# A change to a kernel

A Trainium2 kernel in raw Bass for eight cores. Each change is traced through the code before it is run; then its result is given, and at the end why.

## The inputs

From the reference program:

~~~python
kernel_name = 'mk_seq_postln_d1_jaxref_2048_ff2b0a'
def setup_inputs(seed: int = 0):
    np.random.seed(seed)
    _w = jnp.asarray
    def _L0_attn_setup():
        import jax, jax.numpy as jnp
        import numpy as np
        H = 16
        KVH = 4
        D = 128
        HID = 2048
        EPS = 1e-06
        GROUPS = H // KVH
        def elu_plus_one(x):
            return jax.nn.elu(x) + 1.0
        def _repeat_kv(x, b, s):
            x = x.reshape(b, s, KVH, 1, D)
            x = jnp.broadcast_to(x, (b, s, KVH, GROUPS, D))
            return x.reshape(b, s, H * D)
        def _split_heads(x, b, s, nh):
            return x.reshape(b, s, nh, D).transpose(0, 2, 1, 3)
        key = jax.random.key(seed)
        ks = jax.random.split(key, 8)
        s = 0.02
        return {'hidden_states': jax.random.normal(ks[0], (2, 4096, HID), jnp.float32), 'Wq': jax.random.normal(ks[1], (H * D, HID), jnp.float32) * s, 'bq': jnp.zeros((H * D,), jnp.float32), 'Wk': jax.random.normal(ks[2], (KVH * D, HID), jnp.float32) * s, 'bk': jnp.zeros((KVH * D,), jnp.float32), 'Wv': jax.random.normal(ks[3], (KVH * D, HID), jnp.float32) * s, 'bv': jnp.zeros((KVH * D,), jnp.float32), 'Wo': jax.random.normal(ks[4], (HID, H * D), jnp.float32) * s}
    _L0_attn_in = _L0_attn_setup()
    def _L0_ffn_setup():
        import jax, jax.numpy as jnp
        import numpy as np
        D_MODEL = 2048
        D_FF = 8192
        def absmean_quant(w):
            scale = jnp.mean(jnp.abs(w))
            mask = (jnp.abs(w) >= scale * 0.7).astype(w.dtype)
            return jnp.sign(w) * mask
        key = jax.random.key(seed)
        k_x, k_w1, k_w2 = jax.random.split(key, 3)
        x = jax.random.normal(k_x, (4, 4096, D_MODEL), dtype=jnp.float32)
        w1 = jax.random.normal(k_w1, (D_FF, D_MODEL), dtype=jnp.float32)
        b1 = jnp.zeros((D_FF,), dtype=jnp.float32)
        w2 = jax.random.normal(k_w2, (D_MODEL, D_FF), dtype=jnp.float32)
        b2 = jnp.zeros((D_MODEL,), dtype=jnp.float32)
        return {'x': x, 'w1': w1, 'b1': b1, 'w2': w2, 'b2': b2}
    _L0_ffn_in = _L0_ffn_setup()
    _d = {
        "L0_attn_hidden_states": _L0_attn_in["hidden_states"],
        "L0_attn_Wq": _L0_attn_in["Wq"],
        "L0_attn_bq": _L0_attn_in["bq"],
        "L0_attn_Wk": _L0_attn_in["Wk"],
        "L0_attn_bk": _L0_attn_in["bk"],
        "L0_attn_Wv": _L0_attn_in["Wv"],
        "L0_attn_bv": _L0_attn_in["bv"],
        "L0_attn_Wo": _L0_attn_in["Wo"],
        "L0_ffn_w1": _L0_ffn_in["w1"],
        "L0_ffn_b1": _L0_ffn_in["b1"],
        "L0_ffn_w2": _L0_ffn_in["w2"],
        "L0_ffn_b2": _L0_ffn_in["b2"],
    }
    _x0 = _d["L0_attn_hidden_states"]
    _d["L0_attn_hidden_states"] = jax.random.normal(jax.random.fold_in(jax.random.key(seed), 1), (4, 4096, 2048), dtype=_x0.dtype)
    del _x0
    return _d
~~~

## The kernel

This version passes the check below. Parts that the changes do not touch are left out, as marked.

~~~python
import contextlib
import numpy as np
import concourse.bass as bass
import concourse.mybir as mybir
from concourse.bass_utils import run_bass_kernel_spmd
F32 = mybir.dt.float32
BF16 = mybir.dt.bfloat16
FP8 = mybir.dt.float8e4
AF = mybir.ActivationFunctionType
ALU = mybir.AluOpType
EPS_ATTN = 1e-6
EPS_LN = 1e-5
# ... lines 13 to 16 left out
KB = 1024
# ... lines 18 to 29 left out
NU = 64
# ... lines 31 to 53 left out
WO_BANK = [7, 1, 2, 0]
CL_BANK = [[3, 1, 2, 0], [4, 7, 5, 6], [0, 1, 2, 3], [4, 5, 6, 7]]
F2_BANK = [[4, 5, 6, 7], [0, 1, 2, 3]]
THR1_ITEM = 30
# ... lines 58 to 64 stand in the diff
    es = contextlib.ExitStack()
    def din(name, shape):
        return nc.dram_tensor(name, shape, F32, kind="ExternalInput").ap()
    xb = din("xb", [8, 4, 128, 2048])
    xres = din("xres", [16, 128, 2048])
    wkh = din("wkh", [4, 128, 2048])
# ... lines 71 to 75 left out
    bq = din("bq", [128, 16])
    bk = din("bk", [128, 512])
    bv = din("bv", [128, 512])
    b1 = din("b1", [128, 64])
# ... lines 80 to 95 stand in the diff
    mbf, mbb, mb8 = MB.ap(), MB.bitcast(BF16).ap(), MB.bitcast(FP8).ap()
    mcf, mcb, mc8 = MC.ap(), MC.bitcast(BF16).ap(), MC.bitcast(FP8).ap()
    ident = nc.alloc_sbuf_tensor("ident", [128, 128], BF16).ap()
    kvsb = nc.alloc_sbuf_tensor("kvsb", [128, 512], BF16).ap()
    ksrep = nc.alloc_sbuf_tensor("ksrep", [128, 512], BF16).ap()
    bq_sb = nc.alloc_sbuf_tensor("bq_sb", [128, 16], F32).ap()
    bq1_sb = nc.alloc_sbuf_tensor("bq1_sb", [128, 16], F32).ap()
    b1_sb = nc.alloc_sbuf_tensor("b1_sb", [128, 64], F32).ap()
    stats = nc.alloc_sbuf_tensor("stats", [128, 8 * 24], F32).ap()
# ... lines 105 to 110 stand in the diff
    c_eps_ln = nc.alloc_sbuf_tensor("c_eps_ln", [128, 1], F32).ap()
    PBt = [nc.alloc_psum_tensor(f"PB{i}", [128, 512], F32) for i in range(8)]
    PB = [t.ap() for t in PBt]
# ... lines 114 to 118 left out
    def x_quarter(blk, q):
        base = r3 if blk < 4 else r1
        o = (blk % 4) * 8192 + q * 2048
        return base[:, o:o + 2048]
# ... lines 123 to 126 left out
    def stage(j):
        return maf[:, j * 2048:(j + 1) * 2048] if j < 2 else mbf[:, 0:2048]
# ... lines 129 to 131 left out
    bk1bc, bvbc = mbf[:, 2048:2560], mbf[:, 2560:3072]
# ... lines 133 to 171 left out
        base, o = (rw, 0) if g < 2 else (r1, 0)
        o += ic * 1024 + (g % 2) * 512
        return base[:, o:o + 512]
    def wo_pair(half, pr):
        base, o = (rw, 0) if half == 0 else (r1, 0)
# ... lines 177 to 184 left out
    def zt(i):
        return mcf[:, 2048 + (i % 2) * 512: 2048 + (i % 2 + 1) * 512]
    def w2q_sb(s, g, q):
        if s == 0 and g == 0 and q < W2_PRE:
# ... lines 189 to 194 stand in the diff
        o = (j % 2) * 5120 + i * 1024
        return rw8[:, o:o + 1024]
# ... lines 197 to 199 left out
    def xsum(P, i):
        o = (P * 3 + i) * 4096
        return r1[:, o:o + 4096]
    def tq(u, i):
# ... lines 204 to 212 stand in the diff
    def hid(fc, half):
        if half == 0:
            o = (24576 + fc * 512) if fc < 12 else (fc - 12) * 512 if fc < 60 else 30720 + (fc - 60) * 512
            return r1[:, o:o + 512]
        if fc < 32:
            return rw[:, fc * 512:(fc + 1) * 512]
        return r3[:, 16384 + (fc - 32) * 512: 16384 + (fc - 31) * 512]
    def hid_rows(a, b, half):
# ... lines 221 to 229 stand in the diff
        return stats[:, (c % 8) * 24:(c % 8 + 1) * 24]
    def sem(name):
# ... lines 232 to 240 stand in the diff
    d_wq = sems("d_wq", 3)
    d_wo = sems("d_wo", 2)
    d_yi, d_y, d_x1 = sems("d_yi", 3), sems("d_y", 3), sems("d_x1_", 3)
    d_w2s = sems("d_w2s", 2)
# ... lines 245 to 253 stand in the diff
    (v_init, v_kb, v_sk, v_sv, v_kvev, v_m, v_sq, v_at, v_y, v_bn, v_ag, v_x1, v_xb, v_thr,
     v_b, v_w1, v_w2, v_z, v_bz, v_ln, v_lt, v_bs, v_q, v_wk) = [
        sem(n) for n in ("v_init", "v_kb", "v_sk", "v_sv", "v_kvev", "v_m", "v_sq", "v_at", "v_y",
                         "v_bn", "v_ag", "v_x1", "v_xb", "v_thr", "v_b", "v_w1", "v_w2", "v_z",
                         "v_bz", "v_ln", "v_lt", "v_bs", "v_q", "v_wk")]
    a_e, a_abs, a_eq, a_l, a_r, a_x1T, a_ls, a_rs, a_h, a_c, a_ls2, a_rs2 = [
        sem(n) for n in ("a_e", "a_abs", "a_eq", "a_l", "a_r", "a_x1T", "a_ls", "a_rs", "a_h",
                         "a_c", "a_ls2", "a_rs2")]
    p_id, p_b2, p_bs, p_q = [sem(n) for n in ("p_id", "p_b2", "p_bs", "p_q")]
    M1, M4, M5, M6, M7, M2, M3 = range(1, 8)
    def n_m(u, i):
        return 7 * (u - NU_CL) + i
    C1, C4, C5 = 1, 2, 3
    def n_c(u, i):
        return 3 * (u - NU_CL) + i
    VF1, VF2, VH1, VF, VC21, VH2, VC12, VC22 = range(1, 9)
    def n_q(u, i):
        return 8 * (u - NU_CL) + i
# ... lines 272 to 274 left out
    def n_hs(j):
        return 16 * (j + 1)
    Q5, Q1, Q6, Q7, Q2 = range(1, 6)
    def n_qs(j, i):
        return 5 * (j - NU_CL // 2) + i
# ... lines 280 to 299 left out
    def w2_signal(r):
        return d_s7 if r < W2_PRE else (d_st[0], d_st[1], d_mc)[(r - W2_PRE) % 3]
    def w2_load_no(r):
        if r < W2_PRE:
# ... lines 304 to 323 stand in the diff
            e.dma_start(out=stage(w_slot(i)), in_=w_tile(i)).then_inc(d_st[w_slot(i)], 16)
        for i in range(NW_ATT):
            load_w(i)
# ... lines 327 to 365 left out
        for u in range(NU):
# ... lines 367 to 369 left out
            if u + 2 in PRE2_QUAD:
                load_w2(PRE2_QUAD.index(u + 2))
            if 5 + u < NFC and u >= 1:
                load_w1(4 + u)
        load_w1(NFC - 1)
# ... lines 375 to 431 stand in the diff
        e.memset(ident, 1.0).then_inc(p_id)
        e.wait_ge(p_id, 1)
        e.affine_select(ident, ident, pattern=[[-1, 128]], compare_op=ALU.is_equal, fill=0.0,
                        base=0, channel_multiplier=1).then_inc(p_id)
        for blk in range(1, 8):
            for q in range(4):
                e.dma_start(out=x_quarter(blk, q), in_=xb[blk, q]).then_inc(
# ... lines 439 to 470 left out
        def sum_block(j, i):
            a11, a12 = w_half_block(2 * j, 0), w_half_block(2 * j, 1)
            a21, a22 = w_half_block(2 * j + 1, 0), w_half_block(2 * j + 1, 1)
# ... lines 474 to 478 left out
            else:
# ... lines 480 to 483 left out
                e.tensor_tensor(w_sum(j, k), x, y, op, saturate=False).then_inc(p_q)
        for i in (Q5, Q1, Q6, Q7, Q2):
            sum_block(2, i)
        for u in range(NU_CL, NU):
            j, P = u // 2, u % 2
# ... lines 489 to 543 stand in the diff
            e.wait_ge(v_sv, sc + 1)
            for h in range(4):
                ins = e.matmul(PB[4 + h][:, 0:129], sk_sb(sc)[:, h * 128:(h + 1) * 128],
                               sv_sb(sc)[:, h * 129:(h + 1) * 129],
                               start=(sc == 0), stop=(sc == NSC - 1))
            ins.then_inc(t_kv)
        def quarter(blk, q, w, done):
            for c in range(4):
                if q == 0 and w is wv_sb:
                    e.wait_ge(v_kb, 4 * blk + c + 1)
                elif q == 0 and blk == 1:
                    e.wait_ge(v_sv, c + 1)
                for dc in range(4 * q, 4 * q + 4):
                    ins = e.matmul(PB[c], x_oth(blk, dc)[:, c * 128:(c + 1) * 128], w(dc),
# ... lines 558 to 571 stand in the diff
            quarter(0, q, wv_sb, t_v)
        for q in range(4):
            e.wait_ge(d_xq[q], 16)
# ... lines 575 to 578 left out
        for sc in range(8, NSC):
            blk, cc = sc // 4, sc % 4
# ... lines 581 to 689 left out
        for u in range(NU_CL, NU):
# ... lines 691 to 727 left out
            else:
                e.wait_ge(v_q, n_q(u - 1, VH1))
            product(u, M7, w_sum(j, 3), xsum(P, 2))
            if P == 0:
                e.wait_ge(p_q, n_qs(j, Q2))
            if not first:
                e.wait_ge(v_q, n_q(u - 1, VF))
            product(u, M2, w_sum(j, 4), xblk(P, 0, 0))
# ... lines 736 to 787 stand in the diff
        e.memset(c_eps_at, EPS_ATTN).then_inc(v_init)
        e.memset(c_eps_ln, EPS_LN).then_inc(v_init)
# ... lines 790 to 801 stand in the diff
            if 4 <= sc < 8:
                e.wait_ge(v_sk, sc - 3)
            elif sc >= 10:
                e.wait_ge(v_sk, sc - 1)
            e.tensor_tensor(kb1(sc), PB[bank], bk1bc, ALU.add).then_inc(v_kb)
# ... lines 807 to 966 left out
        for P in range(2):
# ... lines 968 to 1004 left out
        def evict_z(s, g, c):
            i = s * 32 + g * 8 + c
            e.wait_ge(t_z, i + 1)
            e.wait_ge(d_zt[i % 2], 16 * (i // 2 + 1))
            e.tensor_tensor(zt(i), PB[F2_BANK[c // 4][c % 4]], zt(i), ALU.add).then_inc(v_z)
            e.wait_ge(v_z, i + 1)
            e.bn_stats(st(c, g), zt(i)).then_inc(v_bz)
        def aggregate(s):
            e.wait_ge(v_bz, 32 * (s + 1))
            e.wait_ge(a_rs, NCH)
            for c in range(8):
                e.bn_aggr(mv[:, 2 * c:2 * c + 2], st_all(c)).then_inc(v_lt)
        for q in range(W2_PRE, 16):
# ... lines 1018 to 1027 stand in the diff
                for q in range(12, 16):
                    tern_w2(g + 1, q)
                for c in range(4):
# ... lines 1031 to 1065 stand in the diff
            e.wait_ge(d_st[j], N_W[i])
            e.activation(stage(j), stage(j), AF.Abs, accum_out=wsum[:, i:i + 1]).then_inc(a_abs)
# ... lines 1068 to 1072 left out
        for sc in range(NSC):
# ... lines 1074 to 1076 left out
            e.activation(ek(sc), kb1(sc), AF.Exp, bias=c_none).then_inc(a_e)
            for i in w_behind_kv(sc):
                abs_tile(i)
        def inverse(m):
# ... lines 1081 to 1083 left out
            else:
                e.wait_ge(v_sk, NSC)
# ... lines 1086 to 1092 stand in the diff
            if n >= 2:
                e.wait_ge(v_sq, n - 1)
            e.activation(eq(n), PB[n % 3], AF.Exp, bias=bq_sb[:, ic:ic + 1]).then_inc(a_eq)
# ... lines 1096 to 1127 left out
        def rstd_all():
            e.wait_ge(v_lt, 8)
            e.wait_ge(v_x1, NCH)
            e.activation(lnv, mv.rearrange("p (c two) -> p c two", two=2)[:, :, 1], AF.Ln,
                         bias=c_eps_ln).then_inc(a_ls2)
            e.wait_ge(a_ls2, 1)
            e.activation(rstd, lnv, AF.Exp, scale=-0.5).then_inc(a_rs2)
        def load_x1r(s, g, c):
            i = s * 32 + g * 8 + c
            if i == 0:
                for j in range(3):
                    e.wait_ge(d_x1[j], 16 * (6 if j == 0 else 5))
                e.wait_ge(v_thr, N_THR[2])
            if i >= 2:
                e.wait_ge(d_zs[i % 2], n_zst(i - 2))
                e.wait_ge(v_bz, i - 1)
            e.dma_start(out=zt(i), in_=x1s[s * 8 + c, :, g * 512:(g + 1) * 512]).then_inc(d_zt[i % 2], 16)
# ... lines 1145 to 1161 stand in the diff
                gelu(u, th, par, PB[CL_BANK[u][o]])
                if o % 2 == 1:
# ... lines 1164 to 1173 left out
        for u in range(NU_CL, NU):
# ... lines 1175 to 1192 left out
            e.wait_ge(v_q, n_q(u, VF))
            gelu(u, 0, 0, tq(u, 3))
            e.wait_ge(v_q, n_q(u, VC21))
            gelu(u, 0, 1, tq(u, 1))
        store_hid(NU - 1, 0)
        e.wait_ge(v_q, n_q(NU - 1, VC12))
        gelu(NU - 1, 1, 0, tq(NU - 1, 2))
# ... lines 1200 to 1236 stand in the diff
        block.vector(vector_program)
        block.scalar(scalar_program)
# ... lines 1239 to 1265 left out
        b, half = c // 2, c % 2
# ... lines 1267 to 1280 left out
        b, half = c // 2, c % 2
        outp[b, half * 2048:(half + 1) * 2048, :] = res.results[c]["out"]
    return outp
~~~

## The check

Each version is built for the chip and then run in the instruction-level simulator with its race detector on. The run must end, and the outputs must be finite and agree with the reference within bounds. A version can fail by a data race, a semaphore race, a deadlock, NaN or inf, wrong values, a read of memory that it has not written, or a refusal by the build. The simulator fills memory that was never written with NaN and refuses most reads of bytes that still belong to an earlier tile.

## Change 1, to the kernel above

~~~diff
--- before.py
+++ after.py
@@ -58,7 +58,9 @@
 W1_PRE = 4
 PRE_ITEM = [48, 52, 56, 60]
 PRE2_QUAD = [40, 43, 46, 49, 52, 55, 58]
-LN_FIRST = 4
+NV = 8
+NSUM = 16
+SUM_MC = 20
 W2_PRE = 7
 def build_nc():
     nc = bass.Bass("TRN2", target_bir_lowering=False)
@@ -80,16 +82,18 @@
     b2 = din("b2", [128, 2048])
     out = nc.dram_tensor("out", [2048, 2048], F32, kind="ExternalOutput").ap()
     x1s = nc.dram_tensor("x1s", [16, 128, 2048], F32, kind="Internal").ap()
-    hd = nc.dram_tensor("hd", [2, 2, 128, 64 * 512], BF16, kind="Internal").ap()
+    hd = nc.dram_tensor("hd", [2, 128, 64 * 512], BF16, kind="Internal").ap()
+    hdc = nc.dram_tensor("hdc", [2, 4, 128, 64 * 128], BF16, kind="Internal").ap()
+    w2s = nc.dram_tensor("w2s", [2, 5, 128, 32 * 512], FP8, kind="Internal").ap()
     zs = nc.dram_tensor("zs", [16, 128, 2048], F32, kind="Internal").ap()
-    w2qd = nc.dram_tensor("w2qd", [4, 128, 64 * 512], FP8, kind="Internal").ap()
+    w2qd = nc.dram_tensor("w2qd", [4, 128, 64 * 256], BF16, kind="Internal").ap()
     R1 = nc.alloc_sbuf_tensor("R1", [128, 32768], BF16)
     R3 = nc.alloc_sbuf_tensor("R3", [128, 32768], BF16)
     RW = nc.alloc_sbuf_tensor("RW", [128, 16384], BF16)
     MA = nc.alloc_sbuf_tensor("MA", [128, 4096], F32)
     MB = nc.alloc_sbuf_tensor("MB", [128, 4096], F32)
     MC = nc.alloc_sbuf_tensor("MC", [128, 3072], F32)
-    r1, r1f = R1.ap(), R1.bitcast(F32).ap()
+    r1, r1f, r18 = R1.ap(), R1.bitcast(F32).ap(), R1.bitcast(FP8).ap()
     r3, r3f, r38 = R3.ap(), R3.bitcast(F32).ap(), R3.bitcast(FP8).ap()
     rw, rwf, rw8 = RW.ap(), RW.bitcast(F32).ap(), RW.bitcast(FP8).ap()
     maf, mab = MA.ap(), MA.bitcast(BF16).ap()
@@ -105,6 +109,9 @@
     mv = nc.alloc_sbuf_tensor("mv", [128, 16], F32).ap()
     lnv = nc.alloc_sbuf_tensor("lnv", [128, 8], F32).ap()
     rstd = nc.alloc_sbuf_tensor("rstd", [128, 8], F32).ap()
+    mv2 = nc.alloc_sbuf_tensor("mv2", [128, 16], F32).ap()
+    lnv2 = nc.alloc_sbuf_tensor("lnv2", [128, 8], F32).ap()
+    rstd2 = nc.alloc_sbuf_tensor("rstd2", [128, 8], F32).ap()
     thr = nc.alloc_sbuf_tensor("thr", [128, 8], F32).ap()
     c_none = nc.alloc_sbuf_tensor("c_none", [128, 1], F32).ap()
     c_eps_at = nc.alloc_sbuf_tensor("c_eps_at", [128, 1], F32).ap()
@@ -189,6 +196,11 @@
             o = 2 * q * KB if q < 4 else (2 + 2 * q) * KB
             return mb8[:, o:o + 2 * KB]
         return r38[:, q * 2048:(q + 1) * 2048]
+    def w2q_pairs(g, q):
+        if g == 0 and q < W2_PRE:
+            o = q * KB if q < 4 else (1 + q) * KB
+            return mbb[:, o:o + KB]
+        return r3[:, q * 1024:(q + 1) * 1024]
     def w_half_block(fc, hf):
         return w1q_sb(fc)[:, hf * 1024:(hf + 1) * 1024]
     def w_sum(j, i):
@@ -204,9 +216,11 @@
         o = 2560 + ((u % 2) * 4 + i) * 512
         return rwf[:, o:o + 512]
     def hb(P, half, par):
-        base, o = (rw, 13312) if P == 0 else (r1, 30720)
-        o += half * 1024 + par * 512
-        return base[:, o:o + 512]
+        if P == 1:
+            v = hb_half(1, half).rearrange("p (c two s) -> p c two s", c=4, two=2)
+            return v[:, :, par, :]
+        o = 13312 + half * 1024 + par * 512
+        return rw[:, o:o + 512]
     def hb_half(P, half):
         base, o = (rw, 13312) if P == 0 else (r1, 30720)
         return base[:, o + half * 1024: o + (half + 1) * 1024]
@@ -221,9 +235,36 @@
         base, o = (r1, (24576 + a * 512) if a < 12 else (a - 12) * 512 if a < 60 else 30720) if half == 0 else (
             (rw, a * 512) if a < 32 else (r3, 16384 + (a - 32) * 512))
         return base[:, o:o + (b - a) * 512]
-    def zre(c):
-        return stage(c % 3)
-    zbuf = stage
+    zre = mbf[:, 0:2048]
+    def w_blk(i):
+        if i == 1:
+            return r18[:, 0:16 * KB]
+        base, o = {2: (rw8, 0), 3: (r38, 0), 4: (rw8, 16), 5: (r38, 32), 6: (r38, 16), 7: (r38, 48)}[i]
+        return base[:, o * KB:(o + 16) * KB]
+    def h_slot(k):
+        if k < 6:
+            return r1[:, 8192 + k * 4096: 8192 + (k + 1) * 4096]
+        return mbb[:, 4096:8192] if k == 6 else mcb[:, 0:4096]
+    H_SLOT = [(2, 5, 6, 3, 0, 1, 4, 7)]
+    for v in range(1, NV):
+        p = H_SLOT[-1]
+        H_SLOT.append((p[1], p[4], p[5], p[2], p[7], p[0], p[3], p[6]))
+    def h_op(v, i):
+        return h_slot(H_SLOT[v][i - 1])
+    def z_sum(v, half, j):
+        o = half * 2048 + (v % 2 if v < 4 else 1) * 1024 + j * 512
+        return maf[:, o:o + 512]
+    def z_pair(v, half):
+        o = half * 2048 + (v % 2 if v < 4 else 1) * 1024
+        return maf[:, o:o + 1024]
+    def z_row(half):
+        return maf[:, half * 2048:(half + 1) * 2048]
+    def sum_in(n, l, k):
+        o = (n % 2) * 4 * KB + (2 * l + k) * KB
+        return mb8[:, o:o + KB]
+    def sum_out(n, k):
+        o = ((5 * n + k) % 4) * KB
+        return mb8[:, 10 * KB + o: 11 * KB + o] if n < SUM_MC else mc8[:, 8 * KB + o: 9 * KB + o]
     def st(c, g):
         return stats[:, (c % 8) * 24 + g * 6:(c % 8) * 24 + (g + 1) * 6]
     def st_all(c):
@@ -232,9 +273,9 @@
         return es.enter_context(nc.semaphore(name))
     def sems(name, n):
         return [sem(f"{name}{i}") for i in range(n)]
-    d_bq, d_b1, d_bk, d_bv, d_b2 = [sem(n) for n in ("d_bq", "d_b1", "d_bk", "d_bv", "d_b2")]
-    d_wk, d_wv, d_x0, d_xq = sems("d_wk", 4), sems("d_wv", 4), sems("d_x0_", 4), sems("d_xq", 4)
-    d_x = sems("d_x", 8)
+    d_con, d_b2 = sem("d_con"), sem("d_b2")
+    d_wk0, d_kx, d_wv, d_xq = sem("d_wk0"), sems("d_kx", 4), sems("d_wv", 4), sems("d_xq", 4)
+    d_x = {blk: sem(f"d_x{blk}") for blk in range(2, 8)}
     d_st = sems("d_st", 3)
     d_h = sems("d_h", 3)
     d_s7, d_mc = sem("d_s7"), sem("d_mc")
@@ -245,9 +286,10 @@
     d_hs = sems("d_hs", 4)
     d_ha, d_hb = sems("d_ha", 4), sems("d_hb", 4)
     d_zt, d_zs = sems("d_zt", 2), sems("d_zs", 2)
-    d_zl, d_o1, d_zb, d_o2 = sems("d_zl", 3), sems("d_o1_", 3), sems("d_zb", 3), sems("d_o2_", 3)
-    d_w2l = sems("d_w2l", 4)
-    d_o3 = sem("d_o3")
+    d_zl, d_o1, d_o2 = sem("d_zl"), sem("d_o1"), sems("d_o2_", 2)
+    d_sr, d_sw = sems("d_sr", 2), sems("d_sw", 4)
+    d_wl, d_xr, d_zo = sems("d_wl", 7), sems("d_xr", 4), sems("d_zo", 2)
+    v_ln2 = sem("v_ln2")
     t_k, t_v, t_kv, t_q, t_n, t_qk, t_wo, t_tr, t_thr, t_cl, t_m, t_w2, t_z = [
         sem(n) for n in ("t_k", "t_v", "t_kv", "t_q", "t_n", "t_qk", "t_wo", "t_tr", "t_thr",
                          "t_cl", "t_m", "t_w2", "t_z")]
@@ -304,20 +346,34 @@
             return 16 * (r + 1)
         j = (r - W2_PRE) % 3
         return 16 * ((N_ST[j] + 32 if j < 2 else 0) + (r - W2_PRE) // 3 + 1)
+    G5, G2, G1, G4, G3, G7, G6 = range(1, 8)
+    A11, A12, A22, A21 = range(4)
+    F_LAST = {G5: 2, G2: 4, G1: 6, G4: 8, G3: 10, G7: 11, G6: 12}
+    def n_f(v, i):
+        return n_m(NU - 1, M3) + 7 * v + i
+    def n_v(v, k):
+        return n_q(NU - 1, VC22) + 12 * v + k
+    S5, D12, S2, S1, D21 = range(1, 6)
+    def n_s(v, k):
+        return 8 + 5 * v + k
+    def n_sw(n, r):
+        return 16 * len(range(r, 5 * n, 4))
+    def f_bank(v, i):
+        return (7 * v + i + 3) % 8
     def n_zst(i):
         return 16 * (i // 2 + 1)
     def sync_program(e):
-        e.dma_start(out=stage(0), in_=wkh[0]).then_inc(d_wk[0], 16)
-        e.dma_start(out=bk1bc, in_=bk).then_inc(d_bk, 16)
-        e.dma_start(out=bvbc, in_=bv).then_inc(d_bv, 16)
-        e.dma_start(out=bq_sb, in_=bq).then_inc(d_bq, 16)
-        e.dma_start(out=b1_sb, in_=b1).then_inc(d_b1, 16)
+        e.dma_start(out=stage(0), in_=wkh[0]).then_inc(d_wk0, 16)
+        e.dma_start(out=bk1bc, in_=bk).then_inc(d_con, 16)
+        e.dma_start(out=bvbc, in_=bv).then_inc(d_con, 16)
+        e.dma_start(out=bq_sb, in_=bq).then_inc(d_con, 16)
+        e.dma_start(out=b1_sb, in_=b1).then_inc(d_con, 16)
         e.wait_ge(v_sk, 8)
         e.wait_ge(t_kv, 8)
-        def load_hid(P, half, a, b, signal):
-            e.wait_ge(d_hs[2 * P + half], n_hs((b - 1) // 2))
+        def load_hid(half, a, b, signal):
+            e.wait_ge(d_hs[half], n_hs((b - 1) // 2))
             e.dma_start(out=hid_rows(a, b, half),
-                        in_=hd[P, half, :, a * 512:b * 512]).then_inc(signal, 16)
+                        in_=hd[half, :, a * 512:b * 512]).then_inc(signal, 16)
         def load_w(i):
             if W_PREV[i] >= 0:
                 e.wait_ge(a_abs, W_PREV[i] + 1)
@@ -375,57 +431,95 @@
         load_w2(W2_PRE)
         load_w2(W2_PRE + 1)
         e.wait_ge(v_w2, W2_PRE)
-        load_hid(0, 0, 0, 12, d_ha[0])
+        load_hid(0, 0, 12, d_ha[0])
         e.wait_ge(t_m, n_m(62, M3))
-        load_hid(0, 0, 12, 36, d_ha[1])
+        load_hid(0, 12, 36, d_ha[1])
         e.wait_ge(t_m, n_m(63, M3))
         for r in range(W2_PRE + 2, W2_PRE + 5):
             load_w2(r)
-        load_hid(0, 0, 36, 60, d_ha[2])
+        load_hid(0, 36, 60, d_ha[2])
         for r in range(W2_PRE + 5, 15):
             load_w2(r)
         e.wait_ge(d_hs[2], n_hs(31))
         e.wait_ge(d_hs[3], n_hs(31))
-        load_hid(0, 0, 60, 64, d_ha[3])
+        load_hid(0, 60, 64, d_ha[3])
         e.wait_ge(v_q, n_q(63, VC22))
         e.wait_ge(a_h, n_h(63, H22))
         e.wait_ge(d_hs[1], n_hs(31))
-        load_hid(0, 1, 0, 16, d_hb[0])
+        load_hid(1, 0, 16, d_hb[0])
         load_w2(15)
         for i in range(1, 4):
             load_w2(15 + i)
-            load_hid(0, 1, 16 * i, 16 * i + 16, d_hb[i])
+            load_hid(1, 16 * i, 16 * i + 16, d_hb[i])
         for r in range(19, 64):
             load_w2(r)
+        def load_h(v, k):
+            half, kk = (0, 0, 1, 1)[k], (0, 1, 1, 0)[k]
+            dst = h_op(v, {A11: G3, A12: G7, A22: G4, A21: G6}[k])
+            e.dma_start(out=dst, in_=hdc[half, v % 4, :, kk * 4096:(kk + 1) * 4096]).then_inc(d_ha[k], 16)
+        def load_w(gp, i):
+            if i == G5:
+                src = w2qd[2 * gp + 1, :, 8192:16384]
+            elif i == G2:
+                src = w2qd[2 * gp, :, 0:8192]
+            else:
+                src = w2s[gp, {G1: 0, G4: 1, G3: 2, G6: 3, G7: 4}[i]]
+            dst = {G5: r1, G2: rw}[i][:, 0:8192] if i in (G5, G2) else w_blk(i)
+            e.dma_start(out=dst, in_=src).then_inc(d_wl[i - 1], 16)
         e.wait_ge(t_z, 28)
-        load_hid(1, 0, 0, 12, d_ha[0])
-        load_hid(1, 0, 12, 36, d_ha[1])
-        load_hid(1, 0, 36, 60, d_ha[2])
-        load_hid(1, 0, 60, 64, d_ha[3])
-        def reload_w2(g, qt):
-            if qt < 3:
-                e.wait_ge(t_w2, 15 * (3 + g) + 4 * (qt + 1))
-            else:
-                e.wait_ge(t_z, 8 * (4 + g))
-            e.dma_start(out=r38[:, qt * 8192:(qt + 1) * 8192],
-                        in_=w2qd[g, :, qt * 8192:(qt + 1) * 8192]).then_inc(d_w2l[qt], 16)
+        for k in (A11, A12, A22, A21):
+            load_h(0, k)
         e.wait_ge(d_w2s[0], 16 * 32)
         e.wait_ge(d_w2s[1], 16 * 32)
-        for qt in range(4):
-            reload_w2(0, qt)
-        for i in range(4):
-            load_hid(1, 1, 16 * i, 16 * i + 16, d_hb[i])
-        for g in range(1, 4):
-            for qt in range(4):
-                reload_w2(g, qt)
-        for j in range(3):
-            e.wait_ge(d_o2[j], 16 * (3 if j < 2 else 2))
-        e.wait_ge(d_o3, 16)
+        load_w(0, G5)
+        e.wait_ge(t_w2, 45 + 4)
+        load_w(0, G2)
+        for r in range(4):
+            e.wait_ge(d_sw[r], n_sw(NSUM, r))
+        e.wait_ge(t_w2, 45 + 8)
+        load_w(0, G1)
+        load_w(0, G4)
+        e.wait_ge(t_w2, 45 + 12)
+        load_w(0, G3)
+        e.wait_ge(t_z, 32)
+        load_w(0, G7)
+        load_w(0, G6)
+        for v in range(1, NV):
+            if v == 1:
+                e.wait_ge(v_w2, 64)
+            else:
+                e.wait_ge(t_m, n_f(v - 2, G6))
+            e.wait_ge(v_bs, n_s(v - 1, S5))
+            load_h(v, A11)
+            e.wait_ge(t_m, n_f(v - 1, G5))
+            load_h(v, A12)
+            if v == 4:
+                load_w(1, G5)
+                e.wait_ge(t_m, n_f(3, G2))
+                load_w(1, G2)
+            e.wait_ge(t_m, n_f(v - 1, G1))
+            load_h(v, A22)
+            e.wait_ge(t_m, n_f(v - 1, G4))
+            e.wait_ge(v_bs, n_s(v - 1, D21))
+            load_h(v, A21)
+            if v == 4:
+                for r in range(4):
+                    e.wait_ge(d_sw[r], n_sw(2 * NSUM, r))
+                load_w(1, G1)
+                load_w(1, G4)
+                for i in (G3, G7, G6):
+                    e.wait_ge(t_m, n_f(3, i))
+                    load_w(1, i)
+        e.wait_ge(v_ln2, 9)
+        e.dma_start(out=out[1920:2048, 1024:2048], in_=z_row(1)[:, 1024:2048]).then_inc(d_o2[1], 16)
+        e.wait_ge(d_o2[0], 16 * 4)
+        e.wait_ge(d_o2[1], 16 * 5)
+        e.wait_ge(d_o1, 16 * 8)
     def gpsimd_program(e):
         for q in range(4):
             if q >= 1:
-                e.dma_start(out=rw[:, q * 2048:(q + 1) * 2048], in_=wkh[q]).then_inc(d_wk[q], 16)
-            e.dma_start(out=x_quarter(0, q), in_=xb[0, q]).then_inc(d_x0[q], 16)
+                e.dma_start(out=rw[:, q * 2048:(q + 1) * 2048], in_=wkh[q]).then_inc(d_kx[q], 16)
+            e.dma_start(out=x_quarter(0, q), in_=xb[0, q]).then_inc(d_kx[q], 16)
         for q in range(4):
             e.dma_start(out=rw[:, 8192 + q * 2048: 8192 + (q + 1) * 2048],
                         in_=wvh[q]).then_inc(d_wv[q], 16)
@@ -489,55 +583,48 @@
             if j + 1 < 32:
                 for i in (Q5,) if P == 0 else (Q1, Q6, Q7, Q2):
                     sum_block(j + 1, i)
-        def store_w2(g, q):
-            e.wait_ge(v_w2, g * 16 + q + 1)
-            e.dma_start(out=w2qd[g, :, q * 2048:(q + 1) * 2048],
-                        in_=w2q_sb(0, g, q)).then_inc(d_w2s[g % 2], 16)
-        def store_z(s, g, c):
-            i = s * 32 + g * 8 + c
-            e.wait_ge(v_z, i + 1)
-            e.dma_start(out=zs[s * 8 + c, :, g * 512:(g + 1) * 512], in_=zt(i)).then_inc(d_zs[i % 2], 16)
-        for q in range(16):
-            store_w2(0, q)
-        for c in range(4):
-            store_z(0, 0, c)
-        for g in range(4):
-            if g < 3:
-                for q in range(12):
-                    store_w2(g + 1, q)
-            for c in range(4, 8):
-                store_z(0, g, c)
-            if g < 3:
-                for q in range(12, 16):
-                    store_w2(g + 1, q)
-                for c in range(4):
-                    store_z(0, g + 1, c)
-        e.wait_ge(d_zs[0], 16 * 16)
-        e.wait_ge(d_zs[1], 16 * 16)
-        e.wait_ge(d_w2s[0], 16 * 32)
-        e.wait_ge(d_w2s[1], 16 * 32)
-        e.wait_ge(t_z, 32)
-        for c in range(3):
-            e.dma_start(out=zre(c), in_=zs[c]).then_inc(d_zl[c], 16)
+        def load_piece(n):
+            gp, p = n // NSUM, n % NSUM
+            if p == 0:
+                for r in range(2):
+                    e.wait_ge(d_w2s[r], 256 * (gp + 1))
+            for l in range(2):
+                src = w2qd[2 * gp + l].rearrange("p (k c) -> p k c", k=2)[:, :, p * 512:(p + 1) * 512]
+                o = (n % 2) * 2 * KB + l * KB
+                e.dma_start(out=mbb[:, o:o + KB].rearrange("p (k c) -> p k c", k=2),
+                            in_=src).then_inc(d_sr[n % 2], 16)
+        e.wait_ge(t_z, 8)
+        load_piece(0)
+        load_piece(1)
+        for n in range(2 * NSUM):
+            gp, p = n // NSUM, n % NSUM
+            b11, b12, b21, b22 = sum_in(n, 0, 0), sum_in(n, 1, 0), sum_in(n, 0, 1), sum_in(n, 1, 1)
+            e.wait_ge(d_sr[n % 2], 32 * (n // 2 + 1))
+            if n == SUM_MC:
+                e.wait_ge(v_bz, 32)
+                e.wait_ge(d_zs[0], 16 * 16)
+                e.wait_ge(d_zs[1], 16 * 16)
+            for k, (x, y, op) in enumerate(((b11, b22, ALU.add), (b21, b11, ALU.subtract),
+                                            (b12, b22, ALU.subtract), (b11, b12, ALU.add),
+                                            (b21, b22, ALU.add))):
+                m = 5 * n + k
+                if m >= 4:
+                    e.wait_ge(d_sw[m % 4], 16 * (m // 4))
+                e.tensor_tensor(sum_out(n, k), x, y, op, saturate=False).then_inc(p_q)
+                e.wait_ge(p_q, n_qs(31, Q2) + m + 1)
+                e.dma_start(out=w2s[gp, k, :, p * 1024:(p + 1) * 1024],
+                            in_=sum_out(n, k)).then_inc(d_sw[m % 4], 16)
+            if n + 2 < 2 * NSUM:
+                load_piece(n + 2)
         for c in range(8):
+            if c >= 1:
+                e.wait_ge(d_o1, 16 * c)
+            else:
+                for r in range(2):
+                    e.wait_ge(d_zs[r], 16 * 16)
+            e.dma_start(out=zre, in_=zs[c]).then_inc(d_zl, 16)
             e.wait_ge(v_ln, c + 1)
-            e.dma_start(out=out[c * 128:(c + 1) * 128, :], in_=zre(c)).then_inc(d_o1[c % 3], 16)
-            if c + 3 < 8:
-                e.wait_ge(d_o1[c % 3], 16 * (c // 3 + 1))
-                e.dma_start(out=zre(c + 3), in_=zs[c + 3]).then_inc(d_zl[c % 3], 16)
-            if c == LN_FIRST - 1:
-                for k in range(4):
-                    store_z(1, 0, k)
-        for k in range(4, 8):
-            store_z(1, 0, k)
-        for g in range(1, 3):
-            for c in range(8):
-                store_z(1, g, c)
-        for c in range(8):
-            e.wait_ge(v_ln, 8 + c + 1)
-            n = 2048 if c < 7 else 1024
-            e.dma_start(out=out[1024 + c * 128: 1024 + (c + 1) * 128, 0:n],
-                        in_=zbuf(c % 3)[:, 0:n]).then_inc(d_o2[c % 3], 16)
+            e.dma_start(out=out[c * 128:(c + 1) * 128, :], in_=zre).then_inc(d_o1, 16)
     def tensor_program(e):
         def kv_products(sc):
             e.wait_ge(v_sk, sc + 1)
@@ -558,14 +645,11 @@
                                    start=(dc == 0), stop=(dc == 15))
                 if q == 3:
                     ins.then_inc(done)
-        e.wait_ge(d_wk[1], 16)
-        e.wait_ge(d_x0[1], 16)
+        e.wait_ge(d_kx[1], 32)
         for q in range(4):
             if q == 0:
                 e.wait_ge(v_wk, 1)
-            else:
-                e.wait_ge(d_wk[q], 16)
-            e.wait_ge(d_x0[q], 16)
+            e.wait_ge(d_kx[q], 32 if q else 16)
             quarter(0, q, wk_sb, t_k)
         for q in range(4):
             e.wait_ge(d_wv[q], 16)
@@ -736,52 +820,51 @@
             if not first:
                 e.wait_ge(v_q, n_q(u - 1, VH2))
             product(u, M3, w_half_block(2 * j, 0), xblk(P, 0, 1))
-        for s in range(2):
-            for g in range(4 if s == 0 else 3):
-                for P in range(2):
-                    p = s * 8 + 2 * g + P
-                    for q in range(16):
-                        if P == 0:
-                            if s == 0:
-                                e.wait_ge(v_w2, g * 16 + q + 1)
-                            elif q % 4 == 0:
-                                e.wait_ge(d_w2l[q // 4], 16 * (g + 1))
-                        if g == 0 and P == 0 and q in (0, 3, 9, 15):
-                            e.wait_ge(d_ha[(0, 3, 9, 15).index(q)], 16 * (s + 1))
-                        if g == 0 and P == 1 and q % 4 == 0:
-                            e.wait_ge(d_hb[q // 4], 16 * (s + 1))
-                        for j in range(4):
-                            fc = 4 * q + j
-                            for cc in range(4):
-                                if fc == 0:
-                                    if p >= 2:
-                                        e.wait_ge(v_z, 4 * (p - 2) + cc + 1)
-                                    elif p == 0:
-                                        e.wait_ge(a_c, n_c(63, C5))
-                                        e.wait_ge(v_q, n_q(63, VF2) if cc else n_q(62, VC22))
-                                    elif cc == 0:
-                                        e.wait_ge(v_q, n_q(63, VC22))
-                                ins = e.matmul(PB[F2_BANK[P][cc]], hid(fc, P)[:, cc * 128:(cc + 1) * 128],
-                                               w2q_sb(s, g, q)[:, j * 512:(j + 1) * 512],
-                                               start=(fc == 0), stop=(fc == 63))
-                                if fc == 63:
-                                    ins.then_inc(t_z)
-                        if P == 1 and q < 15:
-                            ins.then_inc(t_w2)
-        for c in range(8):
-            e.wait_ge(v_z, 48 + c + 1)
-            for q in range(16):
-                if c == 0 and q % 4 == 0:
-                    e.wait_ge(d_w2l[q // 4], 16 * 4)
-                for j in range(4):
-                    fc = 4 * q + j
-                    ins = e.matmul(PB[F2_BANK[c // 4][c % 4]],
-                                   hid(fc, c // 4)[:, (c % 4) * 128:(c % 4 + 1) * 128],
-                                   w2q_sb(1, 3, q)[:, j * 512:(j + 1) * 512],
-                                   start=(fc == 0), stop=(fc == 63))
-            ins.then_inc(t_z)
+        for g in range(4):
+            for P in range(2):
+                p = 2 * g + P
+                for q in range(16):
+                    if P == 0:
+                        e.wait_ge(v_w2, g * 16 + q + 1)
+                    if g == 0 and P == 0 and q in (0, 3, 9, 15):
+                        e.wait_ge(d_ha[(0, 3, 9, 15).index(q)], 16)
+                    if g == 0 and P == 1 and q % 4 == 0:
+                        e.wait_ge(d_hb[q // 4], 16)
+                    for j in range(4):
+                        fc = 4 * q + j
+                        for cc in range(4):
+                            if fc == 0:
+                                if p >= 2:
+                                    e.wait_ge(v_z, 4 * (p - 2) + cc + 1)
+                                elif p == 0:
+                                    e.wait_ge(a_c, n_c(63, C5))
+                                    e.wait_ge(v_q, n_q(63, VF2) if cc else n_q(62, VC22))
+                                elif cc == 0:
+                                    e.wait_ge(v_q, n_q(63, VC22))
+                            ins = e.matmul(PB[F2_BANK[P][cc]], hid(fc, P)[:, cc * 128:(cc + 1) * 128],
+                                           w2q_sb(0, g, q)[:, j * 512:(j + 1) * 512],
+                                           start=(fc == 0), stop=(fc == 63))
+                            if fc == 63:
+                                ins.then_inc(t_z)
+                    if P == 1 and q < 15:
+                        ins.then_inc(t_w2)
+        for v in range(NV):
+            for i in range(1, 8):
+                m = 7 * v + i - 1
+                if m < 8:
+                    e.wait_ge(v_z, 25 + m)
+                else:
+                    e.wait_ge(v_q, n_v((m - 8) // 7, F_LAST[(m - 8) % 7 + 1]))
+                if v % 4 == 0:
+                    e.wait_ge(d_wl[i - 1], 16 * (v // 4 + 1))
+                if i not in (G4, G3):
+                    e.wait_ge(v_bs, n_s(v, {G5: S5, G2: S2, G1: S1, G7: D12, G6: D21}[i]))
+                for f in range(32):
+                    ins = e.matmul(PB[f_bank(v, i)], h_op(v, i)[:, f * 128:(f + 1) * 128],
+                                   w_blk(i)[:, f * 512:(f + 1) * 512], start=(f == 0), stop=(f == 31))
+                ins.then_inc(t_m)
     def vector_program(e):
-        e.wait_ge(d_wk[0], 16)
+        e.wait_ge(d_wk0, 16)
         e.tensor_copy(rw[:, 0:2048], stage(0)).then_inc(v_wk)
         e.wait_ge(v_wk, 1)
         e.memset(c_none, -1.0).then_inc(v_init)
@@ -790,12 +873,12 @@
         e.memset(ones, 1.0).then_inc(v_init)
         for sc in (0, 1, 2, 3, 8, 9):
             e.memset(sv_sb(sc), 1.0).then_inc(v_init)
-        e.wait_ge(d_bk, 16)
+        e.wait_ge(d_con, 64)
         e.tensor_scalar(bk1bc, bk1bc, 1.0, None, ALU.add).then_inc(v_init)
-        e.wait_ge(d_bq, 16)
+        e.wait_ge(d_con, 64)
         e.tensor_scalar(bq1_sb, bq_sb, 1.0, None, ALU.add).then_inc(v_init)
         e.wait_ge(v_init, 12)
-        e.wait_ge(d_bv, 16)
+        e.wait_ge(d_con, 64)
         bv3 = bvbc.rearrange("p (h e) -> p h e", h=4)
         def add_bk(sc, bank):
             e.wait_ge(t_k, sc + 1)
@@ -1018,10 +1101,39 @@
             tern_w2(0, q)
         for c in range(4):
             evict_z(0, 0, c)
+        def h_sums(v, which):
+            a11, a12, a22, a21 = [h_op(v, i) for i in (G3, G7, G4, G6)]
+            for k in which:
+                e.wait_ge(v_bs, n_s(v, k) - 1)
+                if k == S5:
+                    e.wait_ge(d_ha[A11], 16 * (v + 2))
+                    e.wait_ge(d_ha[A12], 16 * (v + 2))
+                    if v >= 1:
+                        e.wait_ge(t_m, n_f(v - 1, G2))
+                    e.tensor_tensor(h_op(v, G5), a11, a12, ALU.add).then_inc(v_bs)
+                elif k == D12:
+                    e.wait_ge(d_ha[A22], 16 * (v + 2))
+                    e.tensor_tensor(a12, a12, a22, ALU.subtract).then_inc(v_bs)
+                elif k == S2:
+                    e.wait_ge(d_ha[A21], 16 * (v + 2))
+                    if v >= 1:
+                        e.wait_ge(t_m, n_f(v - 1, G3))
+                    e.tensor_tensor(h_op(v, G2), a21, a22, ALU.add).then_inc(v_bs)
+                elif k == S1:
+                    if v >= 1:
+                        e.wait_ge(t_m, n_f(v - 1, G7))
+                    else:
+                        for r in range(4):
+                            e.wait_ge(d_sw[r], n_sw(SUM_MC, r))
+                    e.tensor_tensor(h_op(v, G1), a11, a22, ALU.add).then_inc(v_bs)
+                else:
+                    e.tensor_tensor(a21, a21, a11, ALU.subtract).then_inc(v_bs)
         for g in range(4):
             if g < 3:
                 for q in range(12):
                     tern_w2(g + 1, q)
+            else:
+                h_sums(0, (S5, D12, S2, S1, D21))
             for c in range(4, 8):
                 evict_z(0, g, c)
             if g < 3:
@@ -1031,35 +1143,79 @@
                     evict_z(0, g + 1, c)
         aggregate(0)
         e.wait_ge(v_lt, 8)
-        e.wait_ge(a_rs2, 1)
-        for c in range(8):
-            e.wait_ge(d_zl[c % 3], 16 * (c // 3 + 1))
-            e.tensor_scalar(zre(c), zre(c), mv[:, 2 * c:2 * c + 1], rstd[:, c:c + 1],
+        def add(v, k, half, j, i, before, op=ALU.add):
+            z = z_sum(v, half, j)
+            if before:
+                e.wait_ge(v_q, n_v(v, before))
+            if op == ALU.add:
+                e.tensor_tensor(z, PB[f_bank(v, i)], z, op).then_inc(v_q)
+            else:
+                e.tensor_tensor(z, z, PB[f_bank(v, i)], op).then_inc(v_q)
+        def stats_of(v, k, half, j):
+            e.wait_ge(v_q, n_v(v, k))
+            e.bn_stats(st(half * 4 + v % 4, 2 * (v // 4) + j), z_sum(v, half, j)).then_inc(v_bz)
+        def wait_z(v, half):
+            if v < 4:
+                e.wait_ge(d_xr[2 * half + v % 2], 16 * (v // 2 + 1))
+            else:
+                e.wait_ge(d_xr[2 * half], 32 * (v - 2))
+        def finish(v, half):
+            c, n = half * 4 + v % 4, 2 * (v - 4) + half
+            e.wait_ge(v_bz, 32 + 4 * v + 3 + half)
+            e.bn_aggr(mv2[:, 2 * c:2 * c + 2], st_all(c)).then_inc(v_lt)
+            e.wait_ge(v_lt, 8 + n + 1)
+            e.wait_ge(a_rs2, 2 + n)
+            for o, w in ((0, 2048),) if n < 7 else ((0, 1024), (1024, 1024)):
+                zh = z_row(half)[:, o:o + w]
+                e.tensor_scalar(zh, zh, mv2[:, 2 * c:2 * c + 1], rstd2[:, c:c + 1],
+                                ALU.subtract, ALU.mult).then_inc(v_ln2)
+        def first_ln(c):
+            if c == 0:
+                e.wait_ge(a_rs2, 1)
+            e.wait_ge(d_zl, 16 * (c + 1))
+            e.tensor_scalar(zre, zre, mv[:, 2 * c:2 * c + 1], rstd[:, c:c + 1],
                             ALU.subtract, ALU.mult).then_inc(v_ln)
-            if c == LN_FIRST - 1:
-                for k in range(4):
-                    evict_z(1, 0, k)
-        for k in range(4, 8):
-            evict_z(1, 0, k)
-        for g in range(1, 3):
-            for c in range(8):
-                evict_z(1, g, c)
-        for c in range(8):
-            i = 56 + c
-            e.wait_ge(t_z, i + 1)
-            e.wait_ge(d_zb[c % 3], 32 * (c // 3 + 1))
-            zg = zbuf(c % 3)[:, 1536:2048]
-            e.tensor_tensor(zg, PB[F2_BANK[c // 4][c % 4]], zg, ALU.add).then_inc(v_z)
-            e.wait_ge(v_z, i + 1)
-            e.bn_stats(st(c, 3), zg).then_inc(v_bz)
-            e.wait_ge(v_bz, i + 1)
-            e.bn_aggr(mv[:, 2 * c:2 * c + 2], st_all(c)).then_inc(v_lt)
-            e.wait_ge(v_lt, 8 + c + 1)
-            e.wait_ge(a_rs2, 2 + c)
-            for o, n in ((0, 2048),) if c < 7 else ((0, 1024), (1024, 1024)):
-                zh = zbuf(c % 3)[:, o:o + n]
-                e.tensor_scalar(zh, zh, mv[:, 2 * c:2 * c + 1], rstd[:, c:c + 1],
-                                ALU.subtract, ALU.mult).then_inc(v_ln)
+        for v in range(NV):
+            nxt = v + 1 < NV
+            for half in range(2):
+                wait_z(v, half)
+            e.wait_ge(t_m, n_f(v, G5))
+            add(v, 1, 0, 0, G5, 0, ALU.subtract)
+            add(v, 2, 0, 1, G5, 0)
+            e.wait_ge(t_m, n_f(v, G2))
+            add(v, 3, 1, 0, G2, 0)
+            add(v, 4, 1, 1, G2, 0, ALU.subtract)
+            if nxt:
+                h_sums(v + 1, (S5, D12))
+            if v >= 4:
+                first_ln(2 * (v - 4))
+            e.wait_ge(t_m, n_f(v, G1))
+            add(v, 5, 0, 0, G1, 1)
+            add(v, 6, 1, 1, G1, 4)
+            e.wait_ge(t_m, n_f(v, G4))
+            add(v, 7, 0, 0, G4, 5)
+            add(v, 8, 1, 0, G4, 3)
+            stats_of(v, 8, 1, 0)
+            e.wait_ge(t_m, n_f(v, G3))
+            add(v, 9, 0, 1, G3, 2)
+            add(v, 10, 1, 1, G3, 6)
+            stats_of(v, 9, 0, 1)
+            if v >= 4:
+                first_ln(2 * (v - 4) + 1)
+            if nxt:
+                h_sums(v + 1, (S2,))
+            e.wait_ge(t_m, n_f(v, G7))
+            add(v, 11, 0, 0, G7, 7)
+            stats_of(v, 11, 0, 0)
+            if v >= 4:
+                finish(v, 0)
+            if nxt:
+                h_sums(v + 1, (S1, D21))
+            e.wait_ge(t_m, n_f(v, G6))
+            add(v, 12, 1, 1, G6, 10)
+            stats_of(v, 12, 1, 1)
+            if v >= 4:
+                finish(v, 1)
     def scalar_program(e):
         def abs_tile(i):
             j = w_slot(i)
@@ -1086,7 +1242,7 @@
             e.activation(rn(m), PB[5 + m % 2], AF.Ln, bias=c_eps_at).then_inc(a_l)
             e.wait_ge(a_l, m + 1)
             e.activation(rn(m), rn(m), AF.Exp, scale=-1.0).then_inc(a_r)
-        e.wait_ge(d_bq, 16)
+        e.wait_ge(d_con, 64)
         e.wait_ge(v_sk, NSC)
         for n, (ic, t) in enumerate(QORD):
             e.wait_ge(t_q, n + 1)
@@ -1145,17 +1301,23 @@
         def store_hid(u, half):
             j, P = u // 2, u % 2
             e.wait_ge(a_h, n_h(u, H21 if half == 0 else H22))
-            e.dma_start(out=hd[P, half, :, 2 * j * 512:(2 * j + 2) * 512],
-                        in_=hb_half(P, half)).then_inc(d_hs[2 * P + half], 16)
+            if P == 0:
+                e.dma_start(out=hd[half, :, 2 * j * 512:(2 * j + 2) * 512],
+                            in_=hb_half(P, half)).then_inc(d_hs[half], 16)
+            else:
+                e.dma_start(out=hdc[half, :, :, 2 * j * 128:(2 * j + 2) * 128].rearrange("c p f -> p c f"),
+                            in_=hb_half(P, half).rearrange("p (c f) -> p c f", c=4)).then_inc(d_hs[2 + half], 16)
         def gelu(u, half, par, src):
             j, P = u // 2, u % 2
             if j == 0 and P == 1:
                 e.wait_ge(p_b2, NCH)
             if j >= 1 and par == 0:
                 e.wait_ge(d_hs[2 * P + half], n_hs(j - 1))
+            if P == 1:
+                src = src.rearrange("p (c s) -> p c s", c=4)
             e.activation(hb(P, half, par), src, AF.Gelu,
                          bias=b1_sb[:, 2 * j + par:2 * j + par + 1]).then_inc(a_h)
-        e.wait_ge(d_b1, 16)
+        e.wait_ge(d_con, 64)
         for u in range(NU_CL):
             for o, (th, par) in enumerate(((0, 0), (0, 1), (1, 0), (1, 1))):
                 e.wait_ge(t_cl, 4 * u + o + 1)
@@ -1200,37 +1362,79 @@
         e.wait_ge(v_q, n_q(NU - 1, VC22))
         gelu(NU - 1, 1, 1, tq(NU - 1, 0))
         store_hid(NU - 1, 1)
+        def store_w2(g, q):
+            e.wait_ge(v_w2, g * 16 + q + 1)
+            e.dma_start(out=w2qd[g, :, q * 1024:(q + 1) * 1024],
+                        in_=w2q_pairs(g, q)).then_inc(d_w2s[g % 2], 16)
+        def store_z(g, c):
+            i = g * 8 + c
+            e.wait_ge(v_z, i + 1)
+            e.dma_start(out=zs[c, :, g * 512:(g + 1) * 512], in_=zt(i)).then_inc(d_zs[i % 2], 16)
+        def turn_z(g, a):
+            for c in range(a, a + 4, 2):
+                store_z(g, c)
+                store_z(g, c + 1)
+                for i in range(g * 8 + c + 2, g * 8 + c + 4):
+                    if i < 32:
+                        load_x1r(0, i // 8, i % 8)
+        def load_xr(v, half):
+            if v < 2:
+                e.wait_ge(v_w2, 64)
+            else:
+                e.wait_ge(d_zo[half], 16 * (v - 1))
+                e.wait_ge(v_bz, 32 + 4 * (v - 2) + 3 + half)
+            e.dma_start(out=z_pair(v, half),
+                        in_=x1s[8 + half * 4 + v, :, 0:1024]).then_inc(d_xr[2 * half + v % 2], 16)
+        def load_xg(v, half):
+            c = 8 + half * 4 + v % 4
+            if v == 4:
+                e.wait_ge(d_zo[half], 16 * 4)
+                e.wait_ge(v_bz, 32 + 4 * 3 + 3 + half)
+            else:
+                e.wait_ge(d_o2[half], 16 * (v - 4))
+            e.dma_start(out=z_row(half)[:, 0:1024], in_=zs[c, :, 0:1024]).then_inc(d_xr[2 * half], 16)
+            e.dma_start(out=z_row(half)[:, 1024:2048], in_=x1s[c, :, 1024:2048]).then_inc(d_xr[2 * half], 16)
+        load_x1r(0, 0, 0)
+        load_x1r(0, 0, 1)
+        for q in range(16):
+            store_w2(0, q)
+        turn_z(0, 0)
         for g in range(4):
-            for c in range(8):
-                load_x1r(0, g, c)
+            if g < 3:
+                for q in range(12):
+                    store_w2(g + 1, q)
+            else:
+                for v in range(2):
+                    for half in range(2):
+                        load_xr(v, half)
+            turn_z(g, 4)
+            if g < 3:
+                for q in range(12, 16):
+                    store_w2(g + 1, q)
+                turn_z(g + 1, 0)
         rstd_all()
-        for g in range(3):
-            for c in range(8):
-                load_x1r(1, g, c)
-        for c in range(8):
-            if c == 0:
-                e.wait_ge(d_zs[0], 16 * 28)
-                e.wait_ge(d_zs[1], 16 * 28)
-                for j in range(3):
-                    e.wait_ge(d_o1[j], 16 * (3 if j < 2 else 2))
-            if c < 3:
-                e.dma_start(out=zbuf(c % 3)[:, 0:1536], in_=zs[8 + c, :, 0:1536]).then_inc(d_zb[c % 3], 16)
-                e.dma_start(out=zbuf(c % 3)[:, 1536:2048],
-                            in_=x1s[8 + c, :, 1536:2048]).then_inc(d_zb[c % 3], 16)
-        for c in range(8):
-            e.wait_ge(v_lt, 8 + c + 1)
-            e.wait_ge(v_ln, 8)
-            e.activation(lnv[:, c:c + 1], mv[:, 2 * c + 1:2 * c + 2], AF.Ln, bias=c_eps_ln).then_inc(a_ls2)
-            e.wait_ge(a_ls2, 2 + c)
-            e.activation(rstd[:, c:c + 1], lnv[:, c:c + 1], AF.Exp, scale=-0.5).then_inc(a_rs2)
-            if c + 3 < 8:
-                n = c + 3
-                e.wait_ge(d_o2[c % 3], 16 * (c // 3 + 1))
-                e.dma_start(out=zbuf(n % 3)[:, 0:1536], in_=zs[8 + n, :, 0:1536]).then_inc(d_zb[n % 3], 16)
-                e.dma_start(out=zbuf(n % 3)[:, 1536:2048],
-                            in_=x1s[8 + n, :, 1536:2048]).then_inc(d_zb[n % 3], 16)
-        e.wait_ge(v_ln, 17)
-        e.dma_start(out=out[1920:2048, 1024:2048], in_=zbuf(1)[:, 1024:2048]).then_inc(d_o3, 16)
+        for v in range(4):
+            for half in range(2):
+                e.wait_ge(v_q, n_v(v, 11 + half))
+                e.dma_start(out=zs[8 + half * 4 + v, :, 0:1024],
+                            in_=z_pair(v, half)).then_inc(d_zo[half], 16)
+                if v < 2:
+                    load_xr(v + 2, half)
+                elif v == 3:
+                    load_xg(4, half)
+        for v in range(4, NV):
+            for half in range(2):
+                c, n = half * 4 + v % 4, 2 * (v - 4) + half
+                e.wait_ge(v_lt, 8 + n + 1)
+                e.activation(lnv2[:, c:c + 1], mv2[:, 2 * c + 1:2 * c + 2], AF.Ln, bias=c_eps_ln).then_inc(a_ls2)
+                e.wait_ge(a_ls2, 2 + n)
+                e.activation(rstd2[:, c:c + 1], lnv2[:, c:c + 1], AF.Exp, scale=-0.5).then_inc(a_rs2)
+                e.wait_ge(v_ln2, n + 1)
+                w = 2048 if n < 7 else 1024
+                e.dma_start(out=out[1024 + c * 128: 1024 + (c + 1) * 128, 0:w],
+                            in_=z_row(half)[:, 0:w]).then_inc(d_o2[half], 16)
+                if v + 1 < NV:
+                    load_xg(v + 1, half)
     with nc.Block() as block:
         block.sync(sync_program)
         block.gpsimd(gpsimd_program)
~~~

### Trace

1. Hunks in order.
- Constants: `LN_FIRST` goes; `NV`, `NSUM` and `SUM_MC` come.
- DRAM: `hd` keeps one P; `hdc` and `w2s` are new; `w2qd` becomes BF16 pairs. `r18` is a new view.
- SBUF: `mv2`, `lnv2`, `rstd2` are added.
- Views: `w2q_pairs`, `hb` for P == 1, single `zre`, `w_blk`, `h_slot`/`H_SLOT`, `z_sum`/`z_pair`/`z_row`, `sum_in`/`sum_out`.
- Semaphores: `d_con`, `d_kx` merge old ones and `d_wk0` stands for the old `d_wk[0]`; `d_sr`, `d_sw`, `d_wl`, `d_xr`, `d_zo`, `v_ln2` are new.
- Sync: loads `h_op` slots and `w_blk`. GpSimd: forms weight sums into `w2s` and stores the first layer norm.
- Tensor: s = 1 becomes seven products for each of eight v. Vector: `h_sums`, `add`, `stats_of`, `finish`, `first_ln`. Scalar: takes `store_w2`, `store_z`, the z loads and output stores.

2. Algebra. `sum_in(n, l, k)`: l is the column group, k the half of the contraction. `w2s` slots are 0 = B11+B22, 1 = B21-B11, 2 = B12-B22, 3 = B11+B12, 4 = B21+B22. `load_w` maps `{G1: 0, G4: 1, G3: 2, G6: 3, G7: 4}`; G5 takes `w2qd[2 * gp + 1, :, 8192:16384]` (B22) and G2 `w2qd[2 * gp, :, 0:8192]` (B11). Left operands: G5 A11+A12, G2 A21+A22, G1 A11+A22, G4 A22, G3 A11, G7 A12-A22, G6 A21-A11. The adds give z00 = -G5+G1+G4+G7, z01 = G5+G3, z10 = G2+G4, z11 = -G2+G1+G3+G6. This is Strassen with correct signs. Ternary sums lie in -2..2, exact in FP8.

3. Layout of `hdc`. `hb(1, ..)` is `[128, 4, 128]` inside a (c, two, s) block, and the source is reshaped to c = 4, s = 128. The store writes 256 elements per c at `2 * j * 128`, so fc sits at fc * 128, which `f * 128` reads. A12 is half 0, kk 1; A21 is half 1, kk 0. `load_piece` copies 2 x 512 BF16, which are the bytes (n%2)*4K + l*2K + k*1K of `sum_in`.

4. Do the `H_SLOT` rotations overwrite live data? At v = 0: G5→2, G2→5, G1→6, G4→3, G3→0, G7→1, G6→4, spare 7. At v+1: G5 takes old G2, G2 old G3, G1 old G7, A22 old G1, A11 the spare (G6 of v-1), A12 old G5, A21 old G4. The waits match: S5 on `n_f(v - 1, G2)`, S2 on G3, S1 on G7; loads A12 on G5, A22 on G1, A21 on G4 and `n_s(v - 1, D21)`, A11 on `n_f(v - 2, G6)`. D21 is the last sum of v-1, so vector reads of old A11 and A22 are also past. At v = 1 the spare is MC bytes 0-8K, w2 staging, covered by `e.wait_ge(v_w2, 64)`. In-place `D12` follows S5, and `D21` follows S2, through `n_s(v, k) - 1`.

5. First use of R1, RW, R3. `t_z` 28 means g = 3, P = 0 is done, so the half-0 hidden rows filling R1 are dead before `load_h(0, k)` and G5. G2 in RW 0-16K covers fc 0-15, q 0-3 of P = 1: `45 + 4`. G4 covers fc 16-31: `45 + 8`. G1 in R3 0-16K is w2 q 0-7: same count. G3 at 32K is fc 32-47: `45 + 12`. G7 and G6 wait `t_z` 32. Stores from R3 are done by `d_w2s` at 512 each. The second set at v = 4 waits on the same product of v = 3. All match.

6. MB and MC. `sum_in` uses MB 0-8K and `sum_out` 10-14K; the g = 0 weights there are last read at `t_z` 8, waited, and stored by the `d_w2s` waits. Slot 6 is MB 8-16K: can S1(0) hit an outgoing sum? It waits `n_sw(SUM_MC, r)`: 100 stores, 25 per semaphore, 400. From n = 20 the sums go to MC 8-12K, the `zt` area, after `v_bz` 32 and `d_zs` 256. `zre` is MB 0-8K, loaded after the last pool sum. What else once lived in MB 8-10K during the late phase is in left-out lines; the printed tenant `bk1bc` is early.

7. Does that make a cycle? S1(0) comes before `evict_z(0, 3, 4..7)` on Vector, and pool n = 20 waits for those evictions. S1(0) needs only n < 20; pieces 16-19 need the g = 2, 3 stores, whose ternary work is earlier on Vector and whose stores precede `turn_z(3, 4)` on Scalar. No cycle. Scalar order against Vector: `turn_z(0, 0)` ends loading i = 4, 5, needing `v_bz` 3 and 4, present after evictions 0-3; `store_w2(1, 0..11)` then matches `tern_w2(1, 0..11)`. It repeats for each g.

8. Later cycle check. In iteration v Vector does S5 and D12 of v+1 before reading G1(v). D12 needs A22, loaded after `t_m` of G1(v). PE can finish G1 because its bank was freed by product m-8. S2 needs A21 after G4 and D21(v), both earlier. S1 waits G7(v), just read. At v = 4 sync waits all pool sums, and the pool depends on nothing later. It closes.

9. PSUM. Bank is (m + 4) % 8 with m = 7v + i - 1. m = 0 is bank 4, last used by c = 0 of g = 3, freed at `v_z` 25; m = 4 is bank 0, c = 4, 29. For m >= 8, `F_LAST` names the last reader: 2, 4, 6, 8, 10, 11, 12, matching the keys of `add`. Middle trip m = 30 (v = 4, i = 3) reuses the bank of m = 22 (v = 3, G2), key 4. Correct.

10. Vector read-after-write. The Trainium skill's Vector page says the DRAIN does not protect a same-engine read. The `before` keys are 1, 4, 5, 3, 2, 6, 7, 10, each the previous write of that z. `stats_of` waits its key; `finish` waits `32 + 4 * v + 3 + half`, by when (0,0) or (1,1) has its statistics. `v_q` advances 12 per v in key order.

11. z buffers. v = 0, 1 load MA after `v_w2` 64. v = 2, 3 reload after `d_zo` and `v_bz` of v-2. `load_xg(4)` waits four `d_zo` and the v = 3 statistics; later ones wait `d_o2`. `d_xr[2 * half]` reaches 32 after v = 2, then 64, 96, 128, 160; `32 * (v - 2)` gives 64 to 160. Partial counts cannot satisfy these, as the DMA page warns to wait for the full increment.

12. Semaphore ambiguity. `d_con` is waited only at 64, its total. `d_kx[0]` gets 16, the others 32. `d_sw[m % 4]` has one store in flight, since m waits for m-4. `d_sr` is refilled after its wait. `d_ha` is reissued after the S5, D12, S2 or D21 that waited. `v_ln2` ends at 7 + 2 = 9; `d_o2` at 64 and 80; `d_o1` at 128.

13. Unseen bases: `n_s` assumes `v_bs` stands at 8, and lines 807-966 and 968-1004 hold it. Space: the six large tensors are 208896 bytes; printed small ones come to 3756 with the new 128, against about 212,800 usable. Lines 114-118 are left out, so the total cannot be closed. The second `load_w` in `sync_program` is defined after the one-argument calls.

14. Weighing: no fault found. The riskiest new access is S1(0) writing MB over outgoing sums, closed by `n_sw(SUM_MC, r)`. What remains open is the base of `v_bs` and a small space margin. The forecast is a pass.

Verdict before the run: it passes the check (chance of passing: 80 in 100).

### Result

The version passed the check.

## Why change 1 passed

A near version failed with a semaphore race:

~~~text
SemaphoreRace: SP (I-724) increments semaphore 149:d_ha0 from 32 to 48 and is not ordered after DVE (I-5304)'s wait for it >= 32, which can be met by SP (I-702) (incremented it to 32) and also by this update: on hardware the wait may pass after either.
~~~

From that version to this one:

~~~diff
--- before.py
+++ after.py
@@ -490,4 +490,5 @@
             else:
                 e.wait_ge(t_m, n_f(v - 2, G6))
+            e.wait_ge(v_bs, n_s(v - 1, S5))
             load_h(v, A11)
             e.wait_ge(t_m, n_f(v - 1, G5))
@@ -601,4 +602,5 @@
             e.wait_ge(d_sr[n % 2], 32 * (n // 2 + 1))
             if n == SUM_MC:
+                e.wait_ge(v_bz, 32)
                 e.wait_ge(d_zs[0], 16 * 16)
                 e.wait_ge(d_zs[1], 16 * 16)
@@ -856,7 +858,5 @@
                 if v % 4 == 0:
                     e.wait_ge(d_wl[i - 1], 16 * (v // 4 + 1))
-                if i in (G4, G3):
-                    e.wait_ge(d_ha[A22 if i == G4 else A11], 16 * (v + 2))
-                else:
+                if i not in (G4, G3):
                     e.wait_ge(v_bs, n_s(v, {G5: S5, G2: S2, G1: S1, G7: D12, G6: D21}[i]))
                 for f in range(32):
~~~

The easiest place to break is reuse of one count: every `load_h(v, A11)` adds 16 to `d_ha[0]`, while Vector's S5 waits `16 * (v + 2)`. In the near version, the v = 1 load was held for `v_w2` 64, not for S5 of v = 0. The message names it: SP I-724 takes `d_ha0` from 32 to 48 unordered with DVE I-5304's wait for 32, which I-702 should meet.

`e.wait_ge(v_bs, n_s(v - 1, S5))` removes this, since S5 increments only after passing its wait. The message supplies the ordering rule; the Trainium skill's DMA page gives a reason: two DMAs in flight on one semaphore can fill each other's count.

The near version's tensor program also waited on `d_ha` for G4 and G3. Likely the same fault for G3 (not run separately): in that version the next A11 load follows neither the G3 wait nor the increments it counted. The next A22 load follows G1, issued before G4, but G1 comes after D12's wait for A22, so that load is ordered after the increments that the G4 wait counted. Dropping those waits keeps the data ordered: G5's S5 wait covers A11 for G3, and G1 waits S1, which follows D12's wait for A22.

The hunk with `e.wait_ge(v_bz, 32)` concerns another hazard, which the message does not name: from n = 20 `sum_out` writes the bytes of `zt`, and the `d_zs` waits cover the stores from it but not the last `bn_stats` read.

The other reloads hold too: A12 follows G5, which waited S5; A22 follows G1; A21 follows `n_s(v - 1, D21)`.

On a chip. No chip run of this version is shown, and a pass in the simulator leaves that open.

The trace in hindsight. The forecast was right. Step 12 decided it for `d_ha`: "reissued after the S5, D12, S2 or D21 that waited" is the property the near version lacked, though for A11 the line `e.wait_ge(v_bs, n_s(v - 1, S5))` is not quoted. Step 4 gives only `n_f(v - 2, G6)`, and `v_w2` 64 at v = 1, for A11, and no step says why G4 and G3 need no wait of their own. Step 12's list is wrong in one item: D21 waits only on `v_bs`. Vector's waits on `d_ha` stand in S5, D12 and S2, and D21 counts for A21 because it follows S2. The slot rotation, banks, `d_xr` totals and 208896 and 3756 bytes recount correctly. Steps 6 and 13 rested on left-out lines for MB 8-10K, the `v_bs` base of 8 and the space margin; the pass settles these for the build and simulator only.

To carry over. When successive loads add to one semaphore, check that each new load is ordered after every engine's wait for the previous count, or after the increments that the wait counted, besides checking that its destination is free; a consumer's own wait on that semaphore needs such an order as well.
